# A change to a kernel

A Trainium2 kernel in raw Bass. Each change is traced through the code before it is run; then its result is given, and at the end why.

## The inputs

From the reference program:

~~~python
kernel_name = 'mk_early_fusion_d2_tok_img768_r4_3fa488'
~~~

The reference program's inputs, by name, type and shape:

~~~text
x: float32 [16, 1, 224, 224]
txt: float32 [16, 128, 192]
L0_tok_W: float32 [192, 256]
L0_attn_W_A: float32 [192, 12]
L0_attn_W_V: float32 [192, 192]
L0_attn_W_proj: float32 [192, 192]
L0_attn_b_proj: float32 [192]
L0_ffn_in_weight: float32 [768, 192]
L0_ffn_in_bias: float32 [768]
L0_ffn_out_weight: float32 [768, 192]
L1_attn_sc_token: float32 [1, 196, 192]
L1_attn_W_qkv: float32 [192, 576]
L1_attn_W_proj: float32 [192, 192]
L1_attn_b_proj: float32 [192]
L1_ffn_w_router: float32 [4, 192]
L1_ffn_gamma1: float32 [192]
L1_ffn_beta1: float32 [192]
L1_ffn_w1: float32 [1344, 192]
L1_ffn_b1: float32 [1344]
L1_ffn_w2: float32 [384, 960]
L1_ffn_b2: float32 [384]
~~~

## The kernel

This version passes the check below. Parts that the changes do not touch are left out, as marked.

~~~python
import numpy as np
import concourse.bass as bass
from concourse import mybir
from contextlib import ExitStack
B = 16
IMG, TXT, SC = 196, 128, 196
N = IMG + TXT
C = 192
P, T = 108, 3
KC = 96
KP = 128
H, D = 12, 16
NK1 = N + SC
TK1, KT1 = P, 5
LAST1 = NK1 - (KT1 - 1) * TK1
TK2, KT2 = P, T
FH = 768
FT = FH // 128
E, CAP = 4, N // 2
SCK = (128, C - 128)
PAD = 8 * ((CAP + 7) // 8) - CAP
ROUNDS = (CAP + PAD) // 8
NF = N // 2 + 1
FW = 82
SCALE = float(D) ** -0.5
Q_PARTS = (0, 0, 0, 1, 1, 2)
K_PARTS = (0, 1, 2, 0, 1, 0)
GROUPS = 3
# ... lines 29 to 45 stand in the diff
    "inv_0.1 inv_1.0 inv_1.1 s r proj_0.0 proj_0.1 proj_1 s ln2_0 a",
)
OFF_1 = {"den": -1, "recip": -1, "spread": -1, "norm": -1, "proj4": -1, "ln4": -1, "hx": -1, "t4": -1, "t5": -1,
         "log": -1, "exp": -1, "prob": -1, "prt": -1, "v": 0, "pack2": 0, "hab": 0,
         "t2": 1, "hid": 1, "out": 1, "hc": 1, "ln3": 1, "t3": 1, "qk": 1, "todram": 1, "pack0": 1, "pack1": 1,
         "tok": 2, "hb": 2, "ln1": 2, "t1": 2, "zv": 2, "val": 2, "zs": 2, "zt": 2, "dft": 2, "of": 2, "inv": 2,
         "proj": 2, "ln2_0": 2, "ln2": 1, "xload": 3}
ORDER_2 = (
    "a m m m v_0.0 s m p den m s m pack2 v_0.1 m m s scale0 v_1.0 m scale1",
    "p spread0 s m s m m s s qk0 s spread1 s recip qk1 p r a s s todram qk2",
    "a s",
    "m m m s p s m out_0.0 yload s m m m s a s s norm m m p m out_0.1",
    "out_0.2 m s m out_0.3 s s pack0 a",
    "r p out_1.0 s out_1.1 s s a",
    "fin_0.0 s s m a s s p m",
    "fin_0.1 s s a m s s m fin_1.0 s m s p m m s hold end hid0 hid1 pack1 m m m s tload hid2 p m m",
    "a hid3 r hid4 hid5",
)
OFF_2 = {"den": -1, "recip": -1, "spread": -1, "norm": -1, "fin": -1, "end": -1, "v": 0, "out": 0, "pack2": 0,
         "tload": 0, "hold": -1, "yload": 2, "scale": 1, "qk": 1, "hid": 1, "todram": 1, "pack0": 1, "pack1": 1}
BY_DVE = ("zt", "inv", "proj", "out", "proj4", "log", "prt", "fin", "qk")
BY_ACT = ("tok", "t1", "zv", "val", "dft", "t2", "hid", "t3", "v", "t4", "t5")
def has(i, lo, hi):
    return not isinstance(i, int) or lo <= i <= hi
def stem(name):
    return name.rstrip("0123456789").rstrip("_") if name[:2] != "ln" else name[:3]
def number(name):
    tail = name[len(name.rstrip("0123456789")):]
    return int(tail) if tail else 0
def base(step):
    return step if step in BY_DVE + BY_ACT else stem(step)
class Signal:
    def __init__(self, sem, per, primed=1, first=0):
        self.sem, self.per, self.primed, self.first, self.passed = sem, per, primed, first, 0
    def at(self, i, n):
        return (i + self.primed) * self.per + n
class Ring:
    def __init__(self, name, banks, uses, signal, first):
        self.banks, self.nb, self.side, self.shared = banks, banks.shape[1], 0, ()
        self.start = {use: u for u, (use, _) in enumerate(uses)}
        self.uses = [who for _, who in uses]
# ... lines 87 to 92 left out
    def skip(self, eng, who, i, use):
        u = self.start[use]
        if who == "pe":
# ... lines 96 to 98 left out
            eng.sem_inc(self.full.sem, 1)
        elif self.uses[u] == who:
            s = self.free[who]
            eng.wait_ge(s.sem, s.at(i, self.uses[:u].count(who)))
            eng.sem_inc(s.sem, 1)
# ... lines 104 to 123 left out
    def at(self, i, use):
        return self.banks[:, self.side if self.sharing(i) else self.start[use] % self.nb, :]
# ... lines 126 to 130 left out
class Attention:
    def __init__(self, name, kt, rows, halves, values, order, offsets, lin, mps, signal, first):
# ... lines 133 to 140 left out
        for slot, words in enumerate(order):
# ... lines 142 to 144 left out
            for word in words.split():
                step, _, part = word.partition(".")
                offset = offsets.get(step, offsets.get(base(step)))
# ... lines 148 to 165 left out
                else:
                    self.items.append(("step", step, int(part or 0)))
                    self.parts[step] = int(part or 0) + 1
                    if base(step) in BY_DVE + BY_ACT and not int(part or 0):
                        lin_uses.append((step, "dve" if base(step) in BY_DVE else "act"))
# ... lines 171 to 174 left out
        self.lin_end = sum(kind == "step" and what in self.lin.start and not part for kind, what, part in self.items[:self.end])
# ... lines 176 to 193 left out
    def live(self, item, i):
        kind, what, _ = item
        if kind == "p":
            return False
        if kind == "step":
# ... lines 199 to 202 left out
def build(nc, A):
    fp32, bf16, i32 = mybir.dt.float32, mybir.dt.bfloat16, mybir.dt.int32
    ALU, ACT, AX = mybir.AluOpType, mybir.ActivationFunctionType, mybir.AxisListType
    ctx = ExitStack()
    with ctx:
        def sb(name, shape, dt=fp32):
            return ctx.enter_context(nc.sbuf_tensor(name, shape, dt))
        primed = []
        def signal(name, per=1, prime=1, first=0):
            s = Signal(ctx.enter_context(nc.semaphore(name)), per, prime - first, first)
            if per and prime:
                primed.append(s)
            return s
# ... lines 216 to 220 left out
        w_in = sb("w_in", [KP, 2, FH])
        b_in = sb("b_in", [128, FT])
        w_out = sb("w_out", [128, FT, C])
        w_qkv = sb("w_qkv", [KP, 2, 3 * C])
        w_p1 = sb("w_p1", [128, GROUPS, C])
        b_p1 = sb("b_p1", [P, C])
        w_r = sb("w_r", [KC, 2, E])
        gamma = sb("gamma", [KC, 2])
        beta = sb("beta", [KC, 2])
        w_1 = sb("w_1", [KP, 2, FH + 3 * C])
        w_2 = sb("w_2", [128, FT, C])
        w_2a = sb("w_2a", [128, GROUPS, C])
        b_2 = sb("b_2", [P, 2, C])
        ident = sb("ident", [128, 128])
        identb = sb("identb", [128, 128], bf16)
        dft = sb("dft", [KP, T, 2, 2, FW])
        idft = sb("idft", [KP, 2, 2, N // 2])
        cum = sb("cum", [B * E, B * E])
        cum8 = sb("cum8", [B * E, B * 8])
        dsm = sb("dsm", [P, 36])
        drec = sb("drec", [P, 36])
        bc = sb("bc", [128, GROUPS, N])
        pT = sb("pT", [128, 2, IMG])
        hin = sb("hin", [P, T, C])
        hb = sb("hb", [P, T, C])
        h = sb("h", [P, T, C])
        xn1 = sb("xn1", [P, T, C])
# ... lines 248 to 257 stand in the diff
        nmz = sb("nmz", [H, 1])
        zsum = sb("zsum", [H, 1])
        zrec = sb("zrec", [H, 1])
        zexp = sb("zexp", [H, N])
        vz = sb("vz", [KP, T, C + H])
        vf = sb("vf", [FW, 2, 2, C + H])
        ta = sb("ta", [FW, 2, C])
        of = sb("of", [KP, 2, 2, C])
        aT = sb("aT", [KP, 2, N])
        even = sb("even", [KC, 2, N // 2])
        g = sb("g", [128, FT, N])
        piece = sb("piece", [KP, 3, 3, N], bf16)
        rest = sb("rest", [KP, 3, N])
        qpack = sb("qpack", [KP, H, N], bf16)
        kpack = sb("kpack", [KP, H, NK1], bf16)
        v1 = sb("v1", [KP, KT1, H, 32])
        mxh = sb("mxh", [P, 4, T, 2])
        mx = sb("mx", [P, T, 4])
        mr = sb("mr", [P, T, 4])
        mp = sb("mp", [P, T, 3, 4], bf16)
        mT = sb("mT", [12, N], bf16)
        prob = sb("prob", [128, NP, N])
        av = sb("av", [128, GROUPS, N])
        ha = sb("ha", [P, T, C])
        hc = sb("hc", [P, T, C])
        hab = sb("hab", [P, T, C])
        xna = sb("xna", [P, T, C])
        xn5 = sb("xn5", [P, T, C])
# ... lines 286 to 291 left out
        hx = sb("hx", [P, T, C])
# ... lines 293 to 321 left out
        one = Attention("own_shared", KT1, TK1, 2, v1, ORDER_1, OFF_1, lin, mps, signal, -2)
# ... lines 323 to 330 left out
        def item(eng, who, i, att, quad, sums, maxima, rows, step, entry):
# ... lines 332 to 349 left out
            elif kind == "p":
                if isinstance(i, int) and i in PICKED[att is two]:
                    step("p", 0, 0, "p", None, i)
            elif what == "shared":
                if isinstance(i, int) and i == -1:
                    step(what, 0, 0, what, None, i)
            else:
                j = i + att.offsets[what if what in att.offsets else base(what)]
                if has(j, 0, B - 1):
                    step(base(what), number(what), part, what, j, i)
                elif what in att.lin.start and not part:
                    att.lin.skip(eng, who, i, what)
        def iteration(eng, who, i, att, quad, sums, maxima, rows, step):
            for n, entry in enumerate(att.items):
                first, last = (isinstance(i, int) and i == k for k in (att.first_pass, B))
                if not (first and n < att.begin or last and n >= att.end):
                    item(eng, who, i, att, quad, sums, maxima, rows, step, entry)
        def woven(i):
            def held(entry):
                kind, what, _ = entry
                if i == B - 1:
                    return kind == "m" and what[0] == 0 and ("r", 2, 0) not in passed
                return kind == "a" and what == two.kt - 1 and not any(x[1] == "proj4_1" for x in passed)
# ... lines 373 to 381 left out
            return order + [(two, x) for _, x in rest]
# ... lines 383 to 395 left out
            with eng.Fori(1, PICKED[0][0]) as i:
                run(i)
            after.get(PICKED[0][0] - 1, nothing)()
            for i in range(PICKED[0][0], B - 1):
                run(i)
                after.get(i, nothing)()
        def second_loop(eng, run, after):
            for i in PICKED[1]:
                run(i)
                after.get(i, nothing)()
            with eng.Fori(PICKED[1][-1] + 1, B - 2) as i:
                run(i)
            for i in range(B - 2, B + 1):
                run(i)
        def nothing(*_):
            pass
        def comes_first(att, j):
            return att is two and isinstance(j, int) and j == 0
        loads_first, loads, setup_dve, setup_pe, setup_act, setup_pool, sc_first, sc_rest, sc_mid, sc_pieces, sc_scr, sc_pack = (
            signal(n, 0) for n in ("loads_first", "loads", "setup_dve", "setup_pe", "setup_act", "setup_pool", "sc_first",
                                   "sc_rest", "sc_mid", "sc_pieces", "sc_scr", "sc_pack"))
        x_in = signal("x_in", 48, prime=0)
        hb_ready = signal("hb_ready")
        hab_ready = signal("hab_ready")
        hc_ready = signal("hc_ready")
        ln1_done = signal("ln1_done")
# ... lines 422 to 427 stand in the diff
        even_ready = signal("even_ready", 2)
        lg_ready = signal("lg_ready")
        pe_ready = signal("pe_ready")
        pr_ready = signal("pr_ready")
        hx_ready = signal("hx_ready")
        spilled = signal("spilled", 48)
        picks_in = signal("picks_in", 0)
        picked = signal("picked", 0)
        picks_out = signal("picks_out", 0)
        pick_sums = signal("pick_sums", 0)
        pick_step = signal("pick_step", 0)
        moe_in = signal("moe_in", 96)
        tail_in = signal("tail_in", 32)
        yT_ready = signal("yT_ready", 2)
        fin_ready = signal("fin_ready")
        stored = signal("stored", 16)
        held = signal("held")
        dve_link = signal("dve_link", 0)
        gate_pe, gate_pool, gate_sp = signal("gate_pe", 0), signal("gate_pool", 0), signal("gate_sp", 0)
        MEMSETS_POOL, SETUP_POOL, SETUP_DVE = 10, 14, 10
        block = ctx.enter_context(nc.Block())
        FIRST = [(w_tok, A["w_tok"]), (ident, A["ident"]), (w_a, A["w_a"]), (w_v0, A["w_v0"]), (dft, A["dft"]),
                 (idft, A["idft"]), (w_p0, A["w_p0"])]
        LOADS = [
            (w_in, A["w_in"]), (b_in, A["b_in"]), (w_qkv, A["w_qkv"]), (w_out, A["w_out"]),
            (w_r, A["w_r"]), (gamma, A["gamma"]), (beta, A["beta"]), (w_p1, A["w_p1"]), (w_1, A["w_1"]),
            (cum, A["cum"]), (cum8, A["cum8"])]
        HALF = B * E // 2
        NFIRST, NLOAD = len(FIRST) + 1, len(LOADS) + 7
        w_2s = prob[:, 0:6, 0:C]
        w_2as = prob[:, 6:9, 0:C]
        def tiles2(bank):
            return bank.rearrange("p (t c) -> p t c", t=2)[:, :, 0:C]
        @block.sync
        def _(sp):
            for s in primed:
                sp.sem_inc(s.sem, s.at(s.first, 0) + s.passed)
            for dst, src in FIRST:
                sp.dma_start(dst.ap(), src).then_inc(loads_first.sem, 16)
            sp.dma_start(b_p0[:, :], A["b_p0"].partition_broadcast(P)).then_inc(loads_first.sem, 16)
            for dst, src in LOADS[:4]:
                sp.dma_start(dst.ap(), src).then_inc(loads.sem, 16)
            sp.dma_start(xS[0:KC, :, N:NK1], A["sc"]).then_inc(loads.sem, 16)
            for dst, src in LOADS[4:]:
                sp.dma_start(dst.ap(), src).then_inc(loads.sem, 16)
            sp.dma_start(w_2[:, :, :], A["w_2"][:, 0]).then_inc(loads.sem, 16)
            sp.dma_start(w_2s, A["w_2"][:, 1]).then_inc(loads.sem, 16)
            sp.dma_start(w_2a[:, :, :], A["w_2a"][0]).then_inc(loads.sem, 16)
            sp.dma_start(w_2as, A["w_2a"][1]).then_inc(loads.sem, 16)
            sp.dma_start(b_p1[:, :], A["b_p1"].partition_broadcast(P)).then_inc(loads.sem, 16)
            sp.dma_start(b_2[:, :, :], A["b_2"].partition_broadcast(P)).then_inc(loads.sem, 16)
            def shared_keys():
                sp.wait_ge(setup_pool.sem, MEMSETS_POOL)
# ... lines 481 to 502 left out
            def pack(att, j, q):
                sp.wait_ge(att.scr_in.sem, att.scr_in.at(j, 128))
                sp.sem_inc(gate_sp.sem)
# ... lines 506 to 514 left out
            def denominators(att, name, k, j):
                if name == "den":
# ... lines 517 to 527 left out
                else:
# ... lines 529 to 532 left out
                    for hd in range(4):
                        sp.dma_start(bc[32 * hd:32 * hd + D, :, :], rec_d[hd].partition_broadcast(D)).then_inc(att.bc_in.sem, 16)
            def first_step(name, k, c, what, j, i):
# ... lines 536 to 539 left out
                elif name in ("den", "spread"):
# ... lines 541 to 543 left out
                elif name == "hx":
                    sp.wait_ge(hx_ready.sem, hx_ready.at(j, 1))
                    sp.dma_start(hx_d[j], hx[:, :, :]).then_inc(spilled.sem, 16)
                elif name == "prt":
                    front.emptied(sp, i, "prt")
                    sp.sem_inc(gate_sp.sem)
                    sp.dma_start(pr_d[bass.ds(j * E, E), :], prT[:, :]).then_inc(spilled.sem, 16)
                elif name == "t5" and k == 1:
                    front.emptied(sp, i, "t5_1")
# ... lines 553 to 570 left out
            def second_step(name, k, c, what, j, i):
# ... lines 572 to 576 left out
                    to_dram(two, j)
                elif name in ("den", "spread"):
                    denominators(two, name, k, j)
                elif name == "pack":
                    pack(two, j, k)
                elif name == "end":
                    sp.wait_ge(fin_ready.sem, fin_ready.at(j, 1))
                    sp.dma_start(A["out"][j].rearrange("(t p) c -> p t c", p=P), fin[:, :, :]).then_inc(stored.sem, 16)
                elif name == "tload":
                    sp.wait_ge(fin_ready.sem, fin_ready.at(j - 1, 1))
                    sp.dma_start(gm8[:, :, :], gm_d[:, :, bass.ds(j * 8, 8)]).then_inc(tail_in.sem, 16)
                    sp.dma_start(hxb[:, :, :], hx_d[j]).then_inc(tail_in.sem, 16)
            none = (nothing,) * 4
            first_loop(sp, lambda i: iteration(sp, "sp", i, one, *none, first_step),
                       {PICKED[0][0] - 1: lambda: fetch_picks(0), PICKED[0][-1]: begin_second})
            turn(sp, lambda i, x: item(sp, "sp", i, one, *none, first_step, x), lambda i, x: item(sp, "sp", i, two, *none, second_step, x))
            fetch_picks(1)
            second_loop(sp, lambda i: iteration(sp, "sp", i, two, *none, second_step), {PICKED[1][-1]: lambda: store_picks(1)})
            sp.wait_ge(stored.sem, stored.at(B - 1, 16))
        @block.gpsimd
        def _(pool):
            def load_x(j):
                pool.dma_start(pT[:, :, :], A["x"][j]).then_inc(x_in.sem, 16)
                pool.dma_start(hin[IMG - P:P, 1, :], A["txt"][j, 0:2 * P - IMG, :]).then_inc(x_in.sem, 16)
                pool.dma_start(hin[:, 2, :], A["txt"][j, 2 * P - IMG:TXT, :]).then_inc(x_in.sem, 16)
            load_x(0)
            for n, (x, value) in enumerate(((of[64:KP, :, :, :], 0.0), (xS[KC:KP, :, :], 0.0), (v1[:, :, :, :], 0.0),
                                            (kpack[KC:KP, :, :], 0.0), (yA[KC:KP, :, :], 0.0),
                                            (v1[:, 0:KT1 - 1, :, D:D + 1], 1.0), (v1[0:LAST1, KT1 - 1, :, D:D + 1], 1.0),
                                            (kpack[6 * D:6 * D + 3, :, :], 1.0), (yA[KC:KC + 1, :, :], 1.0),
                                            (bc[:, :, :], 1.0))):
                if n:
                    pool.wait_ge(setup_pool.sem, n)
                nc.gpsimd.memset(x, value).then_inc(setup_pool.sem, 1)
            pool.wait_ge(setup_pool.sem, MEMSETS_POOL)
            def shared_pieces():
                for m, p in enumerate(SCK):
                    pool.wait_ge(sc_rest.sem, m + 1)
                    nc.gpsimd.tensor_copy(piece[0:p, m, 1, 0:SC], rest[0:p, m, 0:SC]).then_inc(sc_mid.sem, 1)
                    pool.wait_ge(sc_mid.sem, m + 1)
                    nc.gpsimd.tensor_tensor(piece[0:p, m, 2, 0:SC], rest[0:p, m, 0:SC], piece[0:p, m, 1, 0:SC],
                                            ALU.subtract).then_inc(sc_pieces.sem, 1)
            def both_layers():
                pool.wait_ge(loads.sem, 16 * NLOAD)
                nc.gpsimd.tensor_tensor(w_2[:, :, :], w_2[:, :, :], w_2s, ALU.add).then_inc(setup_pool.sem, 1)
                nc.gpsimd.tensor_tensor(w_2a[:, :, :], w_2a[:, :, :], w_2as, ALU.add).then_inc(setup_pool.sem, 1)
                nc.gpsimd.tensor_tensor(b_2[:, 0], b_2[:, 0], b_2[:, 1], ALU.add).then_inc(setup_pool.sem, 1)
                pool.wait_ge(setup_pool.sem, SETUP_POOL - 1)
                nc.gpsimd.memset(prob[KC:KP, :, :], 0.0).then_inc(setup_pool.sem, 1)
                pool.wait_ge(setup_pool.sem, SETUP_POOL)
            def parts(att, ring, j, i, m):
                ring.emptied(pool, i, f"qk{m}")
                pool.wait_ge(att.scr_in.sem, att.scr_in.at(j, 0))
                if comes_first(att, j):
                    pool.wait_ge(one.scr_in.sem, one.scr_in.at(B - 1, 128))
                pool.sem_inc(gate_pool.sem)
                nc.gpsimd.tensor_copy(piece[:, m, 1, :], rest[:, m, :]).then_inc(att.second.sem, 1)
# ... lines 634 to 643 stand in the diff
                    pool.wait_ge(hb_ready.sem, hb_ready.at(j - 1, 1))
                    pool.sem_inc(gate_pool.sem)
                    load_x(j)
                elif name == "hx":
                    pool.wait_ge(ln4_done.sem, ln4_done.at(j, 1))
                    pool.wait_ge(spilled.sem, spilled.at(j, 0))
                    nc.gpsimd.tensor_tensor(hx[:, :, :], ha[:, :, :], xna[:, :, :], ALU.add).then_inc(hx_ready.sem, 1)
                elif name == "hab":
                    front.emptied(pool, i, "proj4_1")
                    pool.wait_ge(hc_ready.sem, hc_ready.at(j, 1))
                    for t in range(T):
                        done = nc.gpsimd.tensor_tensor(hab[:, t, :], hc[:, t, :], b_p1[:, :], ALU.add)
                    done.then_inc(hab_ready.sem, 1)
                elif name == "hc":
                    front.emptied(pool, i, "out_1")
                    pool.wait_ge(hab_ready.sem, hab_ready.at(j - 1, 1))
                    pool.sem_inc(gate_pool.sem)
                    nc.gpsimd.tensor_copy(hc[:, :, :], h[:, :, :]).then_inc(hc_ready.sem, 1)
                elif name == "hb":
                    if isinstance(i, int) and i == -2:
                        pool.wait_ge(loads_first.sem, 16 * NFIRST)
                    else:
                        front.emptied(pool, i - 1, "proj_1")
                    front.emptied(pool, i, "tok")
                    pool.wait_ge(x_in.sem, x_in.at(j, 48))
                    for t in range(T):
                        done = nc.gpsimd.tensor_tensor(hb[:, t, :], hin[:, t, :], b_p0[:, :], ALU.add)
# ... lines 671 to 673 left out
            def second_step(name, k, c, what, j, i):
                if name == "qk":
                    parts(two, moe, j, i, k)
                elif name == "hold":
# ... lines 678 to 681 left out
                    pool.sem_inc(gate_pool.sem)
# ... lines 683 to 689 left out
        def _(act):
            def shared_keys():
# ... lines 692 to 694 left out
                act.wait_ge(setup_pool.sem, MEMSETS_POOL)
# ... lines 696 to 699 left out
            def transposed(ring, i, what, dst, k):
                ring.filled(act, i, what)
                nc.scalar.copy(dst[0:KC, k, 0:N], ring.at(i, what)[0:KC, 0:N]).then_inc(ring.free["act"].sem, 1)
# ... lines 703 to 723 left out
            def by_two(ring, i, what, k, dst):
                tiles = slice(0, 2) if k == 0 else slice(2, 3)
                ring.filled(act, i, what)
                nc.scalar.copy(dst[0:P, tiles, 0:C], tiles2(ring.at(i, what))[0:P, 0:2 - k]).then_inc(ring.free["act"].sem, 1)
            def first_step(name, k, c, what, j, i):
# ... lines 729 to 733 left out
                if name == "tok":
# ... lines 735 to 737 left out
                    nc.scalar.copy(hin[:, 0, :], b[0:P, 0, :])
                    nc.scalar.copy(hin[0:IMG - P, 1, :], b[0:IMG - P, 1, :]).then_inc(front.free["act"].sem, 1)
# ... lines 740 to 751 left out
                elif name == "zv":
                    act.wait_ge(nmz_ready.sem, nmz_ready.at(j, 1))
                    nc.scalar.activation(zexp[:, :], front.at(i, "zv")[0:H, 0:N], ACT.Exp, bias=nmz[:, 0:1],
# ... lines 755 to 767 left out
                elif name == "exp":
# ... lines 769 to 787 left out
            def quad(att, i, n):
                if att is one and isinstance(i, int) and i == 0 and n == 0:
                    act.wait_ge(setup_pool.sem, SETUP_POOL)
# ... lines 791 to 797 left out
            def sums(att, j, i, slot):
                if slot % att.kt == att.kt - 1:
                    q = slot // att.kt
                    act.wait_ge(att.summed.sem, att.summed.at(j, 4 * (slot + 1)))
                    if q == 0 and att is one:
                        att.lin.emptied(act, i, "proj4_1")
                    elif q == 0:
                        act.wait_ge(att.normed.sem, att.normed.at(i - 1, 1))
                        if comes_first(att, j):
                            front.emptied(act, B, "proj4_1")
# ... lines 808 to 816 left out
            first_loop(act, lambda i: iteration(act, "act", i, one, quad, sums, nothing, rows, first_step),
                       {-2: lambda: act.wait_ge(loads.sem, 16 * NLOAD)})
            turn(act, lambda i, x: item(act, "act", i, one, quad, sums, nothing, rows, first_step, x),
                 lambda i, x: item(act, "act", i, two, quad, sums, nothing, rows, second_step, x))
            second_loop(act, lambda i: iteration(act, "act", i, two, quad, sums, nothing, rows, second_step), {})
        @block.vector
        def _(dve):
            for x in (xT1[KC:KP, :, :], aT[KC:KP, :, :], vz[KC:KP, :, :], xT2[KC:KP, :, :], qpack[KC:KP, :, :], cntb[:, :, :],
                      selall[:, :], gateall[:, :], work[:, :]):
                nc.vector.memset(x, 0.0).then_inc(setup_dve.sem, 1)
            dve.wait_ge(setup_dve.sem, SETUP_DVE - 1)
            def shared_keys():
                dve.wait_ge(loads_first.sem, 16 * NFIRST)
                nc.vector.tensor_copy(identb[:, :], ident[:, :]).then_inc(setup_dve.sem, 1)
                for m, p in enumerate(SCK):
                    dve.wait_ge(sc_first.sem, m + 1)
                    nc.vector.tensor_tensor(rest[0:p, m, 0:SC], mps[0:p, m, 0:SC], piece[0:p, m, 0, 0:SC],
                                            ALU.subtract).then_inc(sc_rest.sem, 1)
            links = [0]
            def link(ins):
                links[0] += 1
                ins.then_inc(dve_link.sem, 1)
                dve.wait_ge(dve_link.sem, links[0])
            def restart():
                links[0] = 0
                dve.sem_clear(dve_link.sem)
            def statistics(src):
# ... lines 844 to 879 stand in the diff
                nc.vector.tensor_tensor(dst[:, t, :], tiles2(ring.at(i, what))[0:P, 0:2 - k, :], add[:, t, :],
                                        ALU.add).then_inc(ring.free["dve"].sem, 1)
            def rests(att, ring, j, i, what, m):
                ring.filled(dve, i, what)
                dve.wait_ge(att.first.sem, att.first.at(j, m + 1))
                if att is one and isinstance(j, int) and j == 0:
                    dve.wait_ge(sc_pieces.sem, 2)
                if comes_first(att, j):
                    dve.wait_ge(one.third.sem, one.third.at(B - 1, 3))
                dve.wait_ge(att.third.sem, att.third.at(j - 1, m + 1))
                nc.vector.tensor_tensor(rest[:, m, :], ring.at(i, what)[:, 0:N], piece[:, m, 0, :],
                                        ALU.subtract).then_inc(ring.free["dve"].sem, 1)
            def invert(att, j):
                dve.wait_ge(att.den_in.sem, att.den_in.at(j, 16))
                dve.wait_ge(att.rec_out.sem, att.rec_out.at(j - 1, 16))
                if comes_first(att, j):
                    dve.wait_ge(one.rec_out.sem, one.rec_out.at(B - 1, 16))
                nc.vector.reciprocal(drec[:, :], dsm[:, :]).then_inc(att.inverted.sem, 1)
            def normalise(att, j, nav):
                dve.wait_ge(att.bc_in.sem, att.bc_in.at(j, 64))
                for x, q0, q1 in nav:
                    done = nc.vector.tensor_tensor(x, av[:, q0:q1, :], bc[:, q0:q1, :], ALU.mult)
                done.then_inc(att.normed.sem, 1)
            turns = [0, 0]
            def pick(k):
                half = slice(HALF * k, HALF * (k + 1))
                at, turns[k] = turns[k], turns[k] + 1
                if at == 0:
                    dve.wait_ge(picks_in.sem, 16 * (k + 1))
                    nc.vector.memset(work[half, N:], 2.0)
                    nc.vector.tensor_copy(work[half, 0:N], pall[half, :]).then_inc(pick_step.sem, 1)
                if at >= 2 * ROUNDS:
                    return
                dve.wait_ge(pick_step.sem, (2 * ROUNDS + 1) * k + at + 1)
                if at % 2 == 0:
                    nc.vector.max(top8[half, :], work[half, :]).then_inc(pick_step.sem, 1)
                else:
                    nc.vector.match_replace(work[half, :], top8[half, :], work[half, :], -1.0).then_inc(pick_step.sem, 1)
            def first_step(name, k, c, what, j, i):
                free = front.free["dve"].sem
                if name == "shared":
                    shared_keys()
                    return
                if c != one.parts[what] - 1:
                    return
                if name == "p":
                    pick(0)
                elif name == "ln1":
# ... lines 928 to 942 stand in the diff
                                            negate=True).then_inc(nmz_ready.sem, 1)
                elif name == "zs":
                    front.emptied(dve, i, "zv")
                    link(nc.vector.reciprocal(zrec[:, :], zsum[:, :]))
                    nc.vector.tensor_scalar(zexp[:, :], zexp[:, :], zrec[:, 0:1], 1.0 / N, ALU.mult,
                                            ALU.mult).then_inc(zs_ready.sem, 1)
                elif name == "zt":
                    front.filled(dve, i, "zt")
                    nc.vector.tensor_copy(vz[0:P, :, C:C + H], front.at(i, "zt")[0:P, 0:T * H]
                                          .rearrange("p (t h) -> p t h", t=T)).then_inc(free, 1)
                elif name == "of":
                    front.emptied(dve, i, "dft_1")
                    def times(dst, part, other):
                        return nc.vector.tensor_tensor(
                            dst.rearrange("p f (h d) -> p f h d", d=D),
                            vf[:, part, :, 0:C].rearrange("p f (h d) -> p f h d", d=D),
                            vf[:, other, :, C:C + H].rearrange("p f (h a) -> p f h a", a=1).broadcast_to([FW, 2, H, D]),
                            ALU.mult)
                    times(of[0:FW, 0], 0, 0)
                    times(of[0:FW, 1], 1, 0)
                    link(times(ta[:, :, :], 1, 1))
                    link(nc.vector.tensor_tensor(of[0:FW, 0], of[0:FW, 0], ta[:, :, :], ALU.add))
                    link(times(ta[:, :, :], 0, 1))
                    nc.vector.tensor_tensor(of[0:FW, 1], of[0:FW, 1], ta[:, :, :], ALU.subtract).then_inc(of_ready.sem, 1)
                elif name == "inv":
                    front.filled(dve, i, what)
                    dve.wait_ge(even_ready.sem, even_ready.at(j, k + 1))
                    odd = front.at(i, what)[0:KC, 256:256 + N // 2]
                    nc.vector.tensor_tensor(aT[0:KC, k, 0:N // 2], even[:, k, :], odd, ALU.add)
                    nc.vector.tensor_tensor(aT[0:KC, k, N // 2:N], even[:, k, :], odd, ALU.subtract).then_inc(free, 1)
                elif name == "proj":
                    if k == 0:
                        dve.wait_ge(hb_ready.sem, hb_ready.at(j, 1))
                        dve.wait_ge(hc_ready.sem, hc_ready.at(j - 1, 1))
                    residual(front, i, what, k, h, hb)
                elif name == "out":
                    residual(front, i, what, k, h, h)
                elif name == "qk":
                    rests(one, front, j, i, what, k)
                elif name == "recip":
                    invert(one, j)
                elif name == "norm":
                    normalise(one, j, [(av[:, :, :], 0, 3)])
                elif name == "proj4":
                    if k == 0:
                        dve.wait_ge(hab_ready.sem, hab_ready.at(j, 1))
                        dve.wait_ge(hx_ready.sem, hx_ready.at(j, 0))
                    residual(front, i, what, k, ha, hab)
                elif name == "ln4":
                    if k == 0:
# ... lines 993 to 1008 stand in the diff
                    link(nc.vector.tensor_reduce(lmx[:, :], lgp, AX.X, ALU.max))
                    for t in range(T):
                        done = nc.vector.tensor_scalar(lg[:, t, :], lgp[:, t, :], lmx[:, t:t + 1], None, ALU.subtract)
                    done.then_inc(free, 1)
                    front.emptied(dve, i, "log")
                    nc.vector.tensor_copy(nta[:, :], lmx[:, :]).then_inc(lg_ready.sem, 1)
                elif name == "prob":
                    dve.wait_ge(pe_ready.sem, pe_ready.at(j, 1))
                    link(nc.vector.tensor_reduce(lmx[:, :], pr[:, :, :], AX.X, ALU.add))
                    link(nc.vector.reciprocal(nta[:, :], lmx[:, :]))
                    for t in range(T):
                        done = nc.vector.tensor_scalar(pr[:, t, :], pr[:, t, :], nta[:, t:t + 1], None, ALU.mult)
                    done.then_inc(pr_ready.sem, 1)
                elif name == "prt":
                    front.filled(dve, i, "prt")
                    dve.wait_ge(spilled.sem, spilled.at(j, 0))
                    nc.vector.tensor_copy(prT[:, :], front.at(i, "prt")[0:E, 0:N]).then_inc(free, 1)
            def counts_out(k):
                half, cols = slice(HALF * k, HALF * (k + 1)), slice(B * 4 * k, B * 4 * (k + 1))
                assert turns[k] >= 2 * ROUNDS
                dve.wait_ge(pick_step.sem, (2 * ROUNDS + 1) * (k + 1))
                nc.vector.tensor_scalar(selall[half, :], work[half, 0:N], 0.0, None, ALU.is_lt).then_inc(picked.sem, 1)
                dve.wait_ge(picked.sem, 4 * k + 1)
                nc.vector.tensor_tensor(gateall[half, :], selall[half, :], pall[half, :], ALU.mult).then_inc(picked.sem, 1)
                dve.wait_ge(pick_sums.sem, 2 * k + 1)
                nc.vector.tensor_copy(cntall[half, :], lin[half, 0, 0:N]).then_inc(picked.sem, 1)
# ... lines 1035 to 1037 left out
            def maxima(att, i, q, n):
# ... lines 1039 to 1046 left out
                src = [mxh[:, :, :, s].rearrange("p h t -> p t h") for s in range(2)]
                if att.halves == 2:
                    link(nc.vector.tensor_tensor(mx[:, :, :], src[0], src[1], ALU.min))
                else:
                    link(nc.vector.tensor_copy(mx[:, :, :], src[0]))
                link(nc.vector.tensor_copy(mp[:, :, 0, :], mx[:, :, :]))
                link(nc.vector.tensor_tensor(mr[:, :, :], mx[:, :, :], mp[:, :, 0, :], ALU.subtract))
                link(nc.vector.tensor_copy(mp[:, :, 1, :], mr[:, :, :]))
                nc.vector.tensor_tensor(mp[:, :, 2, :], mr[:, :, :], mp[:, :, 1, :], ALU.subtract).then_inc(att.maxed.sem, 1)
            def second_step(name, k, c, what, j, i):
# ... lines 1057 to 1060 left out
                elif name == "scale":
                    dve.wait_ge(moe_in.sem, moe_in.at(j, 96))
                    moe.filled(dve, i, "v_1")
                    nc.vector.tensor_tensor(yT[:, k, :], yB[:, k, :], cntb[:, k, :], ALU.mult).then_inc(yT_ready.sem, 1)
                elif name == "qk":
                    rests(two, moe, j, i, what, k)
                elif name == "out":
# ... lines 1068 to 1070 left out
                    for t in range(2 - k):
                        done = nc.vector.tensor_tensor(acc[:, 2 * k + t, :], tiles2(moe.at(i, what))[0:P, t, :], b_2[:, 0, :], ALU.add)
# ... lines 1073 to 1076 left out
                elif name == "recip":
# ... lines 1078 to 1081 left out
                elif name == "end":
# ... lines 1083 to 1085 left out
                    link(nc.vector.tensor_tensor(
                        fin[:, :, :].rearrange("p t (k c) -> p (t k) c", k=8), acc2[:, :, :].rearrange("p t (k c) -> p (t k) c", k=8),
                        gm8[:, :, :].rearrange("p t (k a) -> p (t k) a", a=1).broadcast_to([P, T * 8, C // 8]), ALU.mult))
                    nc.vector.tensor_tensor(fin[:, :, :], fin[:, :, :], hxb[:, :, :], ALU.add).then_inc(fin_ready.sem, 1)
# ... lines 1090 to 1100 left out
        def _(pe):
            mm = nc.tensor.matmul
            pe.wait_ge(loads_first.sem, 16 * NFIRST)
            pe.wait_ge(setup_dve.sem, SETUP_DVE - 1)
            pe.wait_ge(setup_pool.sem, 1)
            def weights_in():
                pe.wait_ge(loads.sem, 16 * NLOAD)
                pe.wait_ge(setup_pool.sem, MEMSETS_POOL)
# ... lines 1109 to 1119 left out
            def shared_in():
                pe.wait_ge(setup_dve.sem, SETUP_DVE)
# ... lines 1122 to 1124 left out
            def transposes(ring, i, what, k, src):
                b = ring.bank(pe, i, what)
                for t in range(T):
                    done = nc.tensor.transpose(b[0:KC, t * P:(t + 1) * P],
                                               src[:, t, k * KC:(k + 1) * KC], ident[0:P, 0:P])
# ... lines 1130 to 1150 left out
            def quad(att, i, n):
# ... lines 1152 to 1154 left out
                if n == 0 and att is one and isinstance(i, int) and i == 0:
                    pe.wait_ge(setup_pool.sem, SETUP_POOL)
# ... lines 1157 to 1163 left out
            def sums(att, j, i, slot):
                kt = att.kt
                q, k = divmod(slot, kt)
                if slot == 0:
                    att.lin.emptied(pe, i, "v_1")
# ... lines 1169 to 1192 left out
            def rows(att, i, q):
                bank = att.mps.bank(pe, i, ("r", q))
                pe.wait_ge(att.maxed.sem, att.maxed.at(att.batch(i, q), q + 1))
                pe.sem_inc(gate_pe.sem)
# ... lines 1197 to 1202 left out
            def first_step(name, k, c, what, j, i):
# ... lines 1204 to 1217 left out
                elif name == "t1":
                    pe.wait_ge(ln1_done.sem, ln1_done.at(j, 1))
                    transposes(front, i, what, k, xn1)
                elif name == "zv":
                    front.emptied(pe, i, "t1_1")
# ... lines 1223 to 1226 left out
                elif name == "val":
                    front.emptied(pe, i, "t1_1")
                    by_token(front, i, what, 2 * k + c, *pair(xT1, w_v0), P, last)
                elif name == "zt":
                    b = front.bank(pe, i, what)
                    pe.wait_ge(zs_ready.sem, zs_ready.at(j, 1))
                    pe.sem_inc(gate_pe.sem)
# ... lines 1234 to 1256 left out
                elif name == "t2":
                    pe.wait_ge(ln2_done.sem, ln2_done.at(j, 1))
                    transposes(front, i, what, k, xn2)
# ... lines 1260 to 1266 left out
                elif name == "t3":
                    pe.wait_ge(ln3_done.sem, ln3_done.at(j, 1))
                    transposes(front, i, what, k, xn3)
# ... lines 1270 to 1279 left out
                elif name == "t4":
                    pe.wait_ge(ln4_done.sem, ln4_done.at(j, 1))
                    transposes(front, i, what, k, xna)
# ... lines 1283 to 1296 left out
                elif name == "t5":
                    pe.wait_ge(ln4_done.sem, ln4_done.at(j, 2))
                    transposes(front, i, what, k, xn5)
# ... lines 1300 to 1405 left out
~~~

## The check

Each version is built for the chip and then run in the instruction-level simulator with its race detector on. The run must end, and the outputs must be finite and agree with the reference within bounds. A version can fail by a data race, a semaphore race, a deadlock, NaN or inf, wrong values, a read of memory that it has not written, or a refusal by the build. The simulator fills memory that was never written with NaN and refuses most reads of bytes that still belong to an earlier tile. The race detector takes semaphore waits and drains, with what follows from them, as order. Queue order serves between TensorE's matmuls and transposes, except in the row-tile case below; on another engine it does not order a compute instruction's write after an earlier compute instruction's read, whatever the distance. It also counts as data races, when nothing orders them, two engines on one PSUM bank and 32-partition quadrant, reads included; two matmuls from different row tiles of one tiling mode into one bank and quadrant; and two Pool instructions in which different Q7 cores both read or both write the same 16 partitions, the cores being counted from each operand's start partition. A wait on an engine's compute instruction covers its earlier compute instructions. Most reads of SBUF or PSUM bytes last written under another tensor's name are refused, padding included.

## Change 1, to the kernel above

~~~diff
--- before.py
+++ after.py
@@ -29,17 +29,17 @@
 NP = 12
 EPS4, EPS5 = 1e-5, 1e-6
 ORDER_1 = (
-    "a ln2_1 m m m s v_0.0 s ln2_2 ln2_3 s s m v_0.1 m s m p v_1.0 s recip s",
+    "a ln2_1 m m m s v_0.0 s ln2_3 s s m v_0.1 m s m p v_1.0 s recip s",
     "t2_0 m a m s t2_1 m m s",
     "m s a s m hid0 m hid1 pack2",
     "m hid2 shared hid3 s m s m hid4 m m p norm a m",
     "hid5 m m s s m proj4_0.0 m den m proj4_0.1 s spread0 spread1 proj4_1 s s ln4_0 a s hx ln4_1 r ln4_2 s",
     "out_0.0 m m out_0.1 a m p out_0.2 m ln4_3 out_0.3 m out_1.0 m out_1.1",
     "s m s ln3_0 tok.0 s tok.1 m m m s hab t4_0 t4_1 ln3_1 s m hb m a m log m s t5_0",
-    "exp p m ln3_2 s s ln3_3 t5_1 s m m s a",
+    "exp p m s s ln3_3 t5_1 s m m s a",
     "s prob m t3_0 hc m s t3_1 m a ln1_0 m qk0 m m qk1 s m s qk2 s s ln1_1 p r",
     "s todram s prt a s s",
-    "a s t1_0 t1_1 s s ln1_2 ln1_3 zv s",
+    "a s t1_0 t1_1 s s ln1_3 zv s",
     "val_0.0 zs val_0.1 s val_1 pack0 zt s m m m dft_0.0 m m xload p pack1 m a m s m m dft_0.1 m s m m dft_1.0 m m",
     "m dft_1.1 s m of s a s",
     "s m s m m a s inv_0.0 s m m p s m s m m s",
@@ -248,10 +248,10 @@
         xn2 = sb("xn2", [P, T, C])
         xn3 = sb("xn3", [P, T, C])
         st = sb("st", [P, T, 6])
-        mv = sb("mv", [P, T, 2])
-        var = sb("var", [P, 2 * T])
-        rs = sb("rs", [P, 2 * T])
-        nt = sb("nt", [P, 2 * T])
+        mean = [sb(f"mean{n}", [P, T, 2]) for n in range(4)]
+        root = [sb(f"root{n}", [P, T]) for n in range(4)]
+        vars4 = sb("vars4", [P, 2, T])
+        root5 = sb("root5", [P, T])
         xT1 = sb("xT1", [KP, 2, N])
         xT2 = sb("xT2", [KP, 2, N])
         xS = sb("xS", [KP, 2, NK1])
@@ -422,6 +422,10 @@
         ln2_done = signal("ln2_done")
         ln3_done = signal("ln3_done")
         ln4_done = signal("ln4_done", 2)
+        spread_known = [signal(f"ln{n + 1}_spread") for n in range(4)]
+        root_known = [signal(f"ln{n + 1}_root") for n in range(4)]
+        vars_known = signal("ln4_vars")
+        root5_known = signal("ln5_root")
         nmz_ready = signal("nmz_ready")
         zs_ready = signal("zs_ready")
         of_ready = signal("of_ready")
@@ -634,10 +638,21 @@
                 pool.wait_ge(att.second.sem, att.second.at(j, m + 1))
                 nc.gpsimd.tensor_tensor(piece[:, m, 2, :], rest[:, m, :], piece[:, m, 1, :],
                                         ALU.subtract).then_inc(att.third.sem, 1)
+            def reciprocal_roots(n, j):
+                pool.wait_ge(spread_known[n].sem, spread_known[n].at(j, 1))
+                nc.gpsimd.tensor_scalar(root[n][:, :], mean[n][:, :, 1], EPS4, -0.5, ALU.add, ALU.pow).then_inc(root_known[n].sem, 1)
+                if n == 3:
+                    nc.gpsimd.tensor_scalar(vars4[:, 1], mean[n][:, :, 1], 1.0 + EPS5, EPS4 * EPS5, ALU.mult,
+                                            ALU.add).then_inc(vars_known.sem, 1)
+                    pool.wait_ge(vars_known.sem, vars_known.at(j, 1))
+                    nc.gpsimd.tensor_scalar(root5[:, :], vars4[:, 1], 0.0, -0.5, ALU.add, ALU.pow).then_inc(root5_known.sem, 1)
             def first_step(name, k, c, what, j, i):
                 if name == "shared":
                     shared_pieces()
                     both_layers()
+                elif name in ("ln1", "ln2", "ln3", "ln4"):
+                    if k == 1:
+                        reciprocal_roots(number(name) - 1, j)
                 elif name == "xload":
                     front.filled(pool, i, "tok")
                     pool.wait_ge(ln1_done.sem, ln1_done.at(j - 1, 1))
@@ -844,36 +859,23 @@
                 for t in range(T):
                     done = nc.vector.bn_stats(st[:, t, :], src[:, t, :])
                 link(done)
-            def newton(w, times):
-                for _ in range(times):
-                    link(nc.vector.tensor_tensor(nt[:, 0:w], rs[:, 0:w], rs[:, 0:w], ALU.mult))
-                    link(nc.vector.scalar_tensor_tensor(nt[:, 0:w], nt[:, 0:w], -0.5, var[:, 0:w], ALU.mult, ALU.mult))
-                    link(nc.vector.scalar_tensor_tensor(rs[:, 0:w], nt[:, 0:w], 1.5, rs[:, 0:w], ALU.add, ALU.mult))
-            def variances(w):
+            def variances(n):
                 for t in range(T):
-                    done = nc.vector.bn_aggr(mv[:, t, :], st[:, t, :])
-                link(done)
-                done = nc.vector.tensor_scalar(var[:, 0:T], mv[:, :, 1], EPS4, None, ALU.add)
-                if w > T:
-                    done = nc.vector.tensor_scalar(var[:, T:2 * T], mv[:, :, 1], 1.0 + EPS5, EPS4 * EPS5, ALU.mult, ALU.add)
-                link(done)
-                link(nc.vector.tensor_scalar(rs[:, 0:w].bitcast(i32), var[:, 0:w].bitcast(i32), -0.5, 1597463007.0,
-                                             ALU.mult, ALU.add))
-            def normalised(src, dst, scales):
+                    done = nc.vector.bn_aggr(mean[n][:, t, :], st[:, t, :])
+                done.then_inc(spread_known[n].sem, 1)
+            def normalised(src, dst, n, scales):
                 for t in range(T):
-                    done = nc.vector.tensor_scalar(dst[:, t, :], src[:, t, :], mv[:, t, 0:1], scales[:, t:t + 1],
+                    done = nc.vector.tensor_scalar(dst[:, t, :], src[:, t, :], mean[n][:, t, 0:1], scales[:, t:t + 1],
                                                    ALU.subtract, ALU.mult)
                 return done
-            def layernorm(step, src, dst, signals):
+            def layernorm(step, j, n, src, dst, signals):
                 if step == 0:
                     statistics(src)
                 elif step == 1:
-                    variances(T)
-                    newton(T, 1)
-                elif step == 2:
-                    newton(T, 2)
+                    variances(n)
                 else:
-                    normalised(src, dst, rs).then_inc(signals.sem, 1)
+                    dve.wait_ge(root_known[n].sem, root_known[n].at(j, 1))
+                    normalised(src, dst, n, root[n]).then_inc(signals.sem, 1)
             def residual(ring, i, what, k, dst, add):
                 ring.filled(dve, i, what)
                 t = slice(0, 2) if k == 0 else slice(2, 3)
@@ -928,15 +930,15 @@
                     if k == 0:
                         front.emptied(dve, i, "tok")
                         dve.wait_ge(x_in.sem, x_in.at(j, 48))
-                    layernorm(k, hin, xn1, ln1_done)
+                    layernorm(k, j, 0, hin, xn1, ln1_done)
                 elif name == "ln2":
                     if k == 0:
                         front.emptied(dve, i, "proj_1")
-                    layernorm(k, h, xn2, ln2_done)
+                    layernorm(k, j, 1, h, xn2, ln2_done)
                 elif name == "ln3":
                     if k == 0:
                         front.emptied(dve, i, "out_1")
-                    layernorm(k, h, xn3, ln3_done)
+                    layernorm(k, j, 2, h, xn3, ln3_done)
                 elif name == "zv":
                     front.filled(dve, i, "zv")
                     nc.vector.tensor_reduce(nmz[:, 0:1], front.at(i, "zv")[0:H, 0:N], AX.X, ALU.max,
@@ -993,16 +995,13 @@
                         front.emptied(dve, i, "proj4_1")
                         statistics(ha)
                     elif k == 1:
-                        variances(2 * T)
-                        newton(2 * T, 1)
+                        variances(3)
                     elif k == 2:
-                        newton(2 * T, 2)
-                        normalised(ha, xna, rs).then_inc(ln4_done.sem, 1)
+                        dve.wait_ge(root_known[3].sem, root_known[3].at(j, 1))
+                        normalised(ha, xna, 3, root[3]).then_inc(ln4_done.sem, 1)
                     else:
-                        link(nc.vector.tensor_tensor(nt[:, 0:T], rs[:, 0:T], var[:, 0:T], ALU.mult))
-                        link(nc.vector.tensor_tensor(nt[:, 0:T], nt[:, 0:T], rs[:, 0:T], ALU.mult))
-                        link(nc.vector.tensor_tensor(nt[:, 0:T], nt[:, 0:T], rs[:, T:2 * T], ALU.mult))
-                        normalised(ha, xn5, nt).then_inc(ln4_done.sem, 1)
+                        dve.wait_ge(root5_known.sem, root5_known.at(j, 1))
+                        normalised(ha, xn5, 3, root5).then_inc(ln4_done.sem, 1)
                 elif name == "log":
                     front.filled(dve, i, "log")
                     lgp = front.at(i, "log")[0:P, 0:T * E].rearrange("p (t e) -> p t e", t=T)
~~~

### Trace

**Step 1. The diff, in order.**
- `ORDER_1`: drops the words `ln2_2`, `ln3_2` and `ln1_2`. The `ln4` words stay.
- SBUF: `mv`, `var`, `rs`, `nt` go. In come `mean[0..3]` [P,T,2], `root[0..3]` [P,T], `vars4` [P,2,T] and `root5` [P,T].
- Semaphores: ten new ones, `spread_known[4]`, `root_known[4]`, `vars_known`, `root5_known`, each per 1 and primed 1.
- Pool: new `reciprocal_roots(n, j)`, called from `first_step` on `ln1`..`ln4` with k == 1.
- DVE: `newton` is gone. `variances(n)` is only `bn_aggr` plus an increment. `normalised` takes n. `layernorm` step 3 waits for `root_known`.
- DVE `ln1`, `ln2`, `ln3`: new arguments only.
- DVE `ln4`: k = 1 aggregates, k = 2 waits `root_known[3]`, k = 3 waits `root5_known`.
- No PSUM bank is touched.

**Step 2. Names and numbers.** For the word `ln4_1`, `base` goes through `stem`, whose "ln" case returns `name[:3]`, "ln4"; `number("ln4_1")` is 1, so k = 1. On Pool, `number("ln4") - 1` is 3. The index n is therefore right for all four norms. The removed words have no remaining reader in printed code, and k = 3 still selects the `else` of `layernorm`.

**Step 3. Arithmetic.** Old `rs` held (var + EPS4)^-0.5; `root[n]` is add EPS4, then pow -0.5, the same. Old `ln4_3` computed rs·var4·rs·rs5, which equals rs5; `root5` is (v(1+EPS5) + EPS4·EPS5)^-0.5, the same. The two immediates are placed as the two ops need. Operands are fp32 SBUF starting at partition 0, so Pool's lack of PSUM access is not involved. The Trainium skill does not say whether Pool accepts `pow`; nothing printed speaks against it.

**Step 4. Space and semaphore values.** Growth is well under 300 bytes per partition. `at(0, 1)` is (0+1)·1+1 = 2: one from the SP priming, one from the producer. `signal` appends these to `primed` before the SP block reads the list, so both parts arrive.

**Step 5. Do the new buffers race between iterations?**
- `mean[n]`, DVE write for j+1 against Pool read for j: DVE waited `root_known[n].at(j, 1)` earlier, and for n = 3 also `root5_known.at(j, 1)`, which covers the `vars4` read of `mean[3]`.
- `root[n]`, Pool write for j+1 against DVE read for j: Pool waits `spread_known[n].at(j+1, 1)`, raised by a DVE instruction after that read. The same wait covers `root5`, since `ln4_3` for j precedes `ln4_1` for j+1.
- `vars4`: write then read on Pool is closed by `pool.wait_ge(vars_known.sem, vars_known.at(j, 1))`.
- `mean` as pointer scalar on DVE: the `root_known` wait follows Pool's own wait on `bn_aggr`, so that data has landed.

**Step 6. Removed links.** In `variances` the `bn_aggr` loop used to be followed by `link(done)`; now the next `bn_stats` must not overwrite `st` before `bn_aggr` has read it. The sequence of words is ln2_1, ln2_3, ln4_0, ln4_1, ln4_2, ln4_3, ln3_0, ln3_1, ln3_3, ln1_0, ln1_1, ln1_3, ln2_0. Between each `_1` and the next `_0` stands a DVE wait on `root_known` of that norm, which implies `bn_aggr` finished. That reuse holds, given that those waits can be met.

**Step 7. Can Pool always reach `reciprocal_roots` before DVE needs it?** Pool is one instruction stream, and `iteration` goes through `att.items` in order. For ln1, ln2 and ln3 the Pool work sits at `_1` and the DVE wait at `_3`. Around ln1, `ln1_1 p r ... t1_0 ...  ln1_3` contains Pool steps only with earlier needs: `xload`, which waits `ln1_done.at(j - 1, 1)`, comes after `ln1_3`. Around ln3, `ln3_1 s m hb a m log ... ln3_3` has `hb`, waiting on `x_in` and front ring uses. No loop shows there.

For ln4 the row reads `ln4_0 a s hx ln4_1 r ln4_2 s`. The word `hx` stands before `ln4_1`. Offsets are `"hx": -1` and `"ln4": -1`, so both have the same j.

**Step 8. Following i = 1, j = 0.** `has(0, 0, 15)` holds. Pool comes to `hx` first and executes:
- `pool.wait_ge(ln4_done.sem, ln4_done.at(j, 1))`. `ln4_done` is per 2, primed 1: at(0, 1) = 1·2+1 = 3. Priming gives 2. The third count must come from DVE.

DVE goes through `ln4_0` (`statistics(ha)`), `ln4_1` (`variances(3)`, raising `spread_known[3]` to 2), then `ln4_2`:
- `dve.wait_ge(root_known[3].sem, root_known[3].at(j, 1))`, value 2, while priming gives 1. Only then comes `normalised(ha, xna, 3, root[3]).then_inc(ln4_done.sem, 1)`.

The missing increment of `root_known[3]` is in Pool's `reciprocal_roots(3, 0)`, issued at `ln4_1`, behind `hx` in the Pool stream. Pool waits for DVE's `ln4_done` = 3; DVE waits for Pool's `root_known[3]` = 2. Neither wait can be passed.

**Step 9. Could something break the cycle?** Could an earlier increment fill in? For i < 1 the ln4 offset gives j < 0, so `has` is false and neither semaphore moves beyond priming; `ln4_done` has no other printed producer. Could Pool meet the words in another order? Every step word goes through the same `self.items.append(("step", ...))` in word order in the printed lines, and Pool's `hx` branch acts on the spot. Before the change `ln4_2` waited only on DVE links, so Pool could sit at `hx` safely; that freedom is what vanished. The omitted lines of `item` could only matter by reordering, which nothing printed suggests.

**Step 10. Weighing.** The new buffers, values and reuse orders hold up. The Pool/DVE cycle is certain on every schedule, at the first batch reaching ln4, in the i = 1 trip. It would be met before any output is stored. The forecast is a deadlock.

Verdict before the run: it deadlocks (chance of passing: 3 in 100).

### Result

The version was refused by the build.

~~~text
AssertionError: tensor_scalar on nc.gpsimd: op0=add and op1=pow must each be one of bypass, add, subtract, mult, max, min, is_equal, is_gt, is_ge, is_le, is_lt, the Pool engine's TENSOR_SCALAR op set (neuron-cc: NCC_IXCG966 "Instruction engine check failed (Pool)"; a bit-vector op pair is a Vector-engine-only form there, NCC_IBIR766). not_equal and the bit-vector ops run on nc.vector.tensor_scalar; divide, pow, mod and abs_max on neither engine's tensor_scalar
  line 366, in iteration: item(eng, who, i, att, quad, sums, maxima, rows, step, entry)
  line 359, in item: step(base(what), number(what), part, what, j, i)
  line 655, in first_step: reciprocal_roots(number(name) - 1, j)
  line 643, in reciprocal_roots: nc.gpsimd.tensor_scalar(root[n][:, :], mean[n][:, :, 1], EPS4, -0.5, ALU.add, ALU.pow).then_inc(root_known[n].sem, 1)
~~~

## Trying a fix

The message refuses `op0=add`, `op1=pow` in `nc.gpsimd.tensor_scalar`: `pow` is outside Pool's set and, it says, on neither engine's `tensor_scalar`. The line is `root[n]` in `reciprocal_roots`, brought in by change 1; `root5` repeats the slip. A repair must compute both reciprocal roots from allowed operations. The old integer seed ran on DVE, so it returns there. The three Newton rounds stay on Pool, as mult and mult-add steps, each waited for by count. The build also stopped before the cycle of steps 7 and 8 could show: Pool's `hx` awaits `ln4_done`, DVE's `ln4_2` awaits `root_known[3]`, and Pool reaches `ln4_1` only after `hx`. The word `hx` must follow `ln4_2`, so that each wait looks back in word order.

~~~diff
--- before.py
+++ after.py
@@ -34,5 +34,5 @@
     "m s a s m hid0 m hid1 pack2",
     "m hid2 shared hid3 s m s m hid4 m m p norm a m",
-    "hid5 m m s s m proj4_0.0 m den m proj4_0.1 s spread0 spread1 proj4_1 s s ln4_0 a s hx ln4_1 r ln4_2 s",
+    "hid5 m m s s m proj4_0.0 m den m proj4_0.1 s spread0 spread1 proj4_1 s s ln4_0 a s ln4_1 r ln4_2 hx s",
     "out_0.0 m m out_0.1 a m p out_0.2 m ln4_3 out_0.3 m out_1.0 m out_1.1",
     "s m s ln3_0 tok.0 s tok.1 m m m s hab t4_0 t4_1 ln3_1 s m hb m a m log m s t5_0",
@@ -253,4 +253,5 @@
         vars4 = sb("vars4", [P, 2, T])
         root5 = sb("root5", [P, T])
+        square = sb("square", [P, T])
         xT1 = sb("xT1", [KP, 2, N])
         xT2 = sb("xT2", [KP, 2, N])
@@ -425,5 +426,5 @@
         spread_known = [signal(f"ln{n + 1}_spread") for n in range(4)]
         root_known = [signal(f"ln{n + 1}_root") for n in range(4)]
-        vars_known = signal("ln4_vars")
+        pool_link = signal("pool_link", 0)
         root5_known = signal("ln5_root")
         nmz_ready = signal("nmz_ready")
@@ -639,12 +640,24 @@
                 nc.gpsimd.tensor_tensor(piece[:, m, 2, :], rest[:, m, :], piece[:, m, 1, :],
                                         ALU.subtract).then_inc(att.third.sem, 1)
+            def newton(x, value, known, j):
+                pool.sem_clear(pool_link.sem)
+                for lap in range(3):
+                    nc.gpsimd.tensor_tensor(square[:, :], x[:, :], x[:, :], ALU.mult).then_inc(pool_link.sem, 1)
+                    pool.wait_ge(pool_link.sem, 4 * lap + 1)
+                    nc.gpsimd.tensor_tensor(square[:, :], square[:, :], value, ALU.mult).then_inc(pool_link.sem, 1)
+                    pool.wait_ge(pool_link.sem, 4 * lap + 2)
+                    nc.gpsimd.tensor_scalar(square[:, :], square[:, :], -0.5, 1.5, ALU.mult, ALU.add).then_inc(pool_link.sem, 1)
+                    pool.wait_ge(pool_link.sem, 4 * lap + 3)
+                    done = nc.gpsimd.tensor_tensor(x[:, :], x[:, :], square[:, :], ALU.mult)
+                    if lap < 2:
+                        done.then_inc(pool_link.sem, 1)
+                        pool.wait_ge(pool_link.sem, 4 * lap + 4)
+                done.then_inc(known.sem, 1)
+                pool.wait_ge(known.sem, known.at(j, 1))
             def reciprocal_roots(n, j):
                 pool.wait_ge(spread_known[n].sem, spread_known[n].at(j, 1))
-                nc.gpsimd.tensor_scalar(root[n][:, :], mean[n][:, :, 1], EPS4, -0.5, ALU.add, ALU.pow).then_inc(root_known[n].sem, 1)
+                newton(root[n], vars4[:, 0, :], root_known[n], j)
                 if n == 3:
-                    nc.gpsimd.tensor_scalar(vars4[:, 1], mean[n][:, :, 1], 1.0 + EPS5, EPS4 * EPS5, ALU.mult,
-                                            ALU.add).then_inc(vars_known.sem, 1)
-                    pool.wait_ge(vars_known.sem, vars_known.at(j, 1))
-                    nc.gpsimd.tensor_scalar(root5[:, :], vars4[:, 1], 0.0, -0.5, ALU.add, ALU.pow).then_inc(root5_known.sem, 1)
+                    newton(root5, vars4[:, 1, :], root5_known, j)
             def first_step(name, k, c, what, j, i):
                 if name == "shared":
@@ -863,5 +876,14 @@
                 for t in range(T):
                     done = nc.vector.bn_aggr(mean[n][:, t, :], st[:, t, :])
-                done.then_inc(spread_known[n].sem, 1)
+                link(done)
+                done = nc.vector.tensor_scalar(vars4[:, 0, :], mean[n][:, :, 1], EPS4, None, ALU.add)
+                if n == 3:
+                    done = nc.vector.tensor_scalar(vars4[:, 1, :], mean[n][:, :, 1], 1.0 + EPS5, EPS4 * EPS5, ALU.mult, ALU.add)
+                link(done)
+                if n == 3:
+                    nc.vector.tensor_scalar(root5[:, :].bitcast(i32), vars4[:, 1, :].bitcast(i32), -0.5, 1597463007.0,
+                                            ALU.mult, ALU.add)
+                nc.vector.tensor_scalar(root[n][:, :].bitcast(i32), vars4[:, 0, :].bitcast(i32), -0.5, 1597463007.0,
+                                        ALU.mult, ALU.add).then_inc(spread_known[n].sem, 1)
             def normalised(src, dst, n, scales):
                 for t in range(T):
~~~

No `pow` remains, and Pool's operations are mult and mult-add. The waits on `pool_link` and the final wait close each reuse of `square`; DVE overwrites `vars4` only after waiting for the previous norm's root. With `hx` behind `ln4_2`, the Pool/DVE cycle is gone. One semaphore replaces another, and `square` holds 12 bytes per partition. The risks are `pool.sem_clear` inside the loop and left-out code that depends on the place of `hx`. A pass is more likely than not. Chance of passing: 77 in 100.

The patched version passed the check.

The run confirms that the patched version builds and passes; it was not run on a chip. The patch cures the refusal. The move of `hx` was not tested alone. "stay on Pool" is false: the old `newton` ran on DVE, and the patch puts those rounds on Pool. It gives up a part of the change, since DVE again forms the variances and seeds. No other printed line needs mending.

## Why change 1 failed

The rule that decides the case is the message's: the build accepts a Pool `tensor_scalar` only if each of its two ops is in a fixed set, and raising to a power is outside it. Before the change these lines were safe because DVE seeded the root through an integer view and refined it with mult and add alone.

The word `hx` concerns a second rule. One engine's stream may not wait for another engine's step that itself needs a later word of the first stream. The build stopped before any run could test it.

On a chip. The build refuses this version, so no program exists and nothing reaches a chip.

The trace in hindsight. Step 3 went wrong. It recorded no rule that admits `pow` on Pool, then closed with "nothing printed speaks against it": the absence of a rule was taken as permission. The printed code gave a warning. The visible Pool arithmetic used only `ALU.add` and `ALU.subtract` in `tensor_tensor`, so both `tensor_scalar` on Pool and `ALU.pow` were new among the printed lines. The op list itself stands only in the message; the warning called for an open risk of refusal.

Step 10 passed over that risk and forecast a deadlock, though a refusal by the build precedes any run.

The cycle of steps 7 to 9 follows from the printed waits but was not run. The patched version does not have it: its order is `ln4_1 r ln4_2 hx`. Step 4's values stand. Step 6 began its word list at `ln2_1` and closed with `ln2_0`, which is sound as a cycle.

To carry over. When a change moves arithmetic to another engine, check every op of each new instruction against what that engine's form of the instruction accepts, and leave the step open as a risk of refusal if no rule is at hand. Here `ALU.pow` was refused in `tensor_scalar`, while Newton rounds of mult and add on Pool passed.
